# Layer-norm offset moved from GpSimd to the Vector engine, with the first phase's Vector and Scalar work reordered

A Trainium2 kernel in raw Bass, reviewed for correctness before it was run.

## The reference

~~~python
import numpy as np
import jax
import jax.numpy as jnp
def _softmax(x, axis=-1):
    return jax.nn.softmax(x, axis=axis)
def _gelu(x):
    return jax.nn.gelu(x, approximate=True)
def _silu(x):
    return jax.nn.silu(x)
def _sigmoid(x):
    return jax.nn.sigmoid(x)
def _layernorm(x, axis=-1, eps=1e-05):
    m = jnp.mean(x, axis=axis, keepdims=True)
    v = jnp.var(x, axis=axis, keepdims=True)
    return (x - m) / jnp.sqrt(v + eps)
def _scatter_add(tgt, idx, src, axis=0):
    return tgt.at[idx].add(src)
def _segment_sum(src, seg, n):
    return jax.ops.segment_sum(src, seg, n)
kernel_name = 'mk_adj_preln_d2_adj_r2_517814'
def setup_inputs(seed: int=0):
    np.random.seed(seed)
    _w = jnp.asarray
    def _rec_inputs():
        import jax
        import jax.numpy as jnp
        _gk = jax.random.key(seed)
        x = 0.0001732 + 1 * jax.random.normal(jax.random.fold_in(_gk, 1), (5120, 64), jnp.float32)
        _a = jax.random.bernoulli(jax.random.fold_in(_gk, 2), 0.0015625, (5120, 5120))
        _af = _a.astype(jnp.float32)
        _af = _af * jax.random.uniform(jax.random.fold_in(_gk, 3), (5120, 5120), jnp.float32, 0.05, 0.02)
        adj = _af
        return (x, adj)
    x, adj = _rec_inputs()
    def _L0_gnn_setup():
        import jax, jax.numpy as jnp
        import numpy as np
        N_USERS = 2048
        N_ITEMS = 3072
        EMB = 64
        LN_EPS = 1e-05
        key = jax.random.key(seed)
        ks = jax.random.split(key, 10)
        N = N_USERS + N_ITEMS
        ego = jax.random.normal(ks[0], (N, EMB), jnp.float32)
        adj = (jax.random.uniform(ks[1], (N, N), jnp.float32) < 0.01).astype(jnp.float32) * 0.02
        xav = float(np.sqrt(6.0 / (EMB + EMB)))
        W_u = jax.random.uniform(ks[2], (EMB, EMB), jnp.float32, -xav, xav)
        W_i = jax.random.uniform(ks[3], (EMB, EMB), jnp.float32, -xav, xav)
        diag_u = jax.random.uniform(ks[4], (N_USERS,), jnp.float32, 0.99, 1.01)
        diag_i = jax.random.uniform(ks[5], (N_ITEMS,), jnp.float32, 0.99, 1.01)
        par_u = jax.random.uniform(ks[6], (2,), jnp.float32, 0.0, 0.99)
        par_i = jax.random.uniform(ks[7], (2,), jnp.float32, 0.0, 0.99)
        ln_gamma = jnp.ones((EMB,), jnp.float32)
        ln_beta = jnp.zeros((EMB,), jnp.float32)
        return {'ego_embeddings': ego, 'adj': adj, 'W_u': W_u, 'diag_u': diag_u, 'par_u': par_u, 'W_i': W_i, 'diag_i': diag_i, 'par_i': par_i, 'ln_gamma': ln_gamma, 'ln_beta': ln_beta}
    _L0_gnn_all = _L0_gnn_setup()
    _L0_gnn_in = {k: v for k, v in _L0_gnn_all.items() if k in ('W_u', 'diag_u', 'par_u', 'W_i', 'diag_i', 'par_i', 'ln_gamma', 'ln_beta')}
    del _L0_gnn_all
    def _L1_gnn_setup():
        import jax, jax.numpy as jnp
        import numpy as np
        N = 8192
        F = 64
        O = 64
        key = jax.random.key(seed)
        k1, k2, k3 = jax.random.split(key, 3)
        features = jax.random.normal(k1, (N, F), dtype=jnp.float32)
        adj = jax.random.uniform(k2, (N, N), dtype=jnp.float32)
        W = jax.random.normal(k3, (O, 2 * F), dtype=jnp.float32)
        return {'features': features, 'adj': adj, 'W': W}
    _L1_gnn_all = _L1_gnn_setup()
    _L1_gnn_in = {k: v for k, v in _L1_gnn_all.items() if k in ('W',)}
    del _L1_gnn_all
    return {'x': x, 'adj': adj, 'L0_gnn_W_u': _L0_gnn_in['W_u'], 'L0_gnn_diag_u': _L0_gnn_in['diag_u'], 'L0_gnn_par_u': _L0_gnn_in['par_u'], 'L0_gnn_W_i': _L0_gnn_in['W_i'], 'L0_gnn_diag_i': _L0_gnn_in['diag_i'], 'L0_gnn_par_i': _L0_gnn_in['par_i'], 'L0_gnn_ln_gamma': _L0_gnn_in['ln_gamma'], 'L0_gnn_ln_beta': _L0_gnn_in['ln_beta'], 'L1_gnn_W': _L1_gnn_in['W']}
def reference(x, adj, L0_gnn_W_u, L0_gnn_diag_u, L0_gnn_par_u, L0_gnn_W_i, L0_gnn_diag_i, L0_gnn_par_i, L0_gnn_ln_gamma, L0_gnn_ln_beta, L1_gnn_W):
    import jax
    import jax.numpy as jnp
    def _L0_gnn_ref(ego_embeddings, adj, W_u, diag_u, par_u, W_i, diag_i, par_i, ln_gamma, ln_beta):
        import jax, jax.numpy as jnp
        import numpy as np
        N_USERS = 2048
        N_ITEMS = 3072
        EMB = 64
        LN_EPS = 1e-05
        nu = diag_u.shape[0]
        res = ego_embeddings
        ego_u = ego_embeddings[:nu]
        ego_i = ego_embeddings[nu:]
        u = par_u[0] * par_u[1] * (diag_u[:, None] * ego_u @ W_u) + ego_u
        i = par_i[0] * par_i[1] * (diag_i[:, None] * ego_i @ W_i) + ego_i
        e = jnp.concatenate([u, i], axis=0)
        h = adj @ (adj.T @ e)
        mu = jnp.mean(h, axis=-1, keepdims=True)
        var = jnp.var(h, axis=-1, keepdims=True)
        out = (h - mu) * jax.lax.rsqrt(var + LN_EPS) * ln_gamma + ln_beta + res
        return out
    def _L1_gnn_ref(features, adj, W):
        import jax, jax.numpy as jnp
        import numpy as np
        N = 8192
        F = 64
        O = 64
        deg = jnp.sum(adj, axis=1, keepdims=True)
        neigh = adj @ features / (deg + 1.0)
        data = jnp.concatenate([features, neigh], axis=-1)
        return data @ W.T
    h = jnp.maximum(_layernorm(x, axis=-1), 0.0)
    x = x + _L0_gnn_ref(h, adj, L0_gnn_W_u, L0_gnn_diag_u, L0_gnn_par_u, L0_gnn_W_i, L0_gnn_diag_i, L0_gnn_par_i, L0_gnn_ln_gamma, L0_gnn_ln_beta)
    h = jnp.maximum(_layernorm(x, axis=-1), 0.0)
    x = x + _L1_gnn_ref(h, adj, L1_gnn_W)
    return x
_drawn_inputs = setup_inputs
def setup_inputs(seed=0):
    import zlib
    import numpy as np
    out = dict(_drawn_inputs(seed))
    spreads = {'L0_gnn_ln_gamma': (1.0, 0.2), 'L0_gnn_ln_beta': (0.0, 0.1)}
    factors = {}
    for name, (base, spread) in spreads.items():
        noise = np.random.default_rng([zlib.crc32(name.encode()), seed]).standard_normal(out[name].shape)
        drawn = base * np.exp(spread * noise) if base else spread * noise
        out[name] = jnp.asarray(drawn.astype(out[name].dtype))
    for name, factor in factors.items():
        out[name] = (out[name] * factor).astype(out[name].dtype)
    return out
~~~

## The kernel before

This version passed the check below.

~~~python
from contextlib import ExitStack
import concourse.bass as bass
from concourse import mybir
F32 = mybir.dt.float32
F32R = mybir.dt.float32r
BF16 = mybir.dt.bfloat16
ALU = mybir.AluOpType
ACT = mybir.ActivationFunctionType
AX = mybir.AxisListType
P = 128
N = 5120
D = 64
EPS = 1e-5
NT = N // P
BANK = 512
W = 256
CB = W // P
NB = N // W
Y = BANK // P
NU = NT // Y
SLOTS = 10
G = BANK // D
NG = NT // G
UT = 2048 // P
WUI = 0
WBD = WUI + 4 * D
DIAG = WBD + 4 * D
PAR = DIAG + NT
GAM = PAR + 4
BET = GAM + D
SMALL = BET + D
IN_PSUM = [0, 2, 4, 6]
IN_SBUF = [g for g in range(NU) if g not in IN_PSUM]
NS = len(IN_SBUF)
RES = NB - 1
BU = NB - 1
assert NU % SLOTS == 0 and NB % SLOTS == 0 and NU % 2 == 0 and BU % 2 == 1
def build(nc, x, units, units_T, small, out):
    with ExitStack() as ctx:
        def sb(name, shape, dt=F32):
            return ctx.enter_context(nc.sbuf_tensor(name, shape, dt))
        def sem(name):
            return ctx.enter_context(nc.semaphore(name))
        kept = sb("kept", [P, 2, CB, N], F32R)
        nat = sb("nat", [P, SLOTS, Y * W])
        ring = sb("ring", [P, 4, 2, BANK], F32R)
        eg = sb("eg", [P, NT, 2, D], F32R)
        hT = sb("hT", [P, N])
        xr = sb("xr", [P, NT, D])
        tT = sb("tT", [P, W])
        th = sb("th", [P, CB, 2, D], F32R)
        yT = sb("yT", [P, BANK])
        ident = sb("ident", [P, P])
        twoid = sb("twoid", [P, D])
        zeros = sb("zeros", [P, BANK], BF16)
        degp = sb("degp", [P, NT, NB])
        rdeg = sb("rdeg", [P, 3, NT])
        coef = sb("coef", [P, NT])
        parp = sb("parp", [P, 2])
        sm = sb("sm", [P, SMALL])
        eps = sb("eps", [P, 1])
        first = sb("first", [P, 1])
        fb = sb("fb", [P, 2, G, D])
        fT = sb("fT", [P, G // 2, P])
        st = sb("st", [P, 4, G, 6])
        mv = sb("mv", [P, 4, G, 2])
        sd = sb("sd", [P, 4, G])
        rs = sb("rs", [P, 4, G])
        nm = sb("nm", [P, 2, G])
        wui = sm[:, WUI:WBD].rearrange("p (w h d) -> p w h d", w=2, h=2)
        wbd = sm[:, WBD:DIAG].rearrange("p (h m) -> p h m", h=2)
        par = sm[:, PAR:GAM].rearrange("p (w n) -> p w n", w=2)
        gam, bet = sm[:, GAM:BET], sm[:, BET:SMALL]
        h0 = hT[:, 0:NT * D].rearrange("p (k d) -> p k d", d=D)
        hn = hT[:].rearrange("p (c q) -> p c q", c=NG)[:, :, 0:G * D]
        hn = hn.rearrange("p c (y d) -> p c y d", d=D)
        ps = ctx.enter_context(nc.psum_tensor("ps", [P, 8 * BANK], F32))
        ACC, TB, TR = 4, 5, 6
        YG, HB, FB = 2, 5, 7
        BACC, BFIN = 0, 6
        def bank(b, n=BANK):
            return ps[:, b * BANK:b * BANK + n]
        def tiles(b, n=G):
            return bank(b, n * D).rearrange("p (y d) -> p y d", d=D)
        yg = ps[:, YG * BANK:(YG + 2) * BANK].rearrange("p (y m d) -> p y m d", m=2, d=D)
        x_landed = [sem(f"x_landed{g}") for g in range(NG)]
        small_landed = sem("small_landed")
        landed = [sem(f"landed{s}") for s in range(SLOTS)]
        stored = sem("stored")
        consts = sem("consts")
        vec = sem("vec")
        pool_own = sem("pool_own")
        h0_var = sem("h0_var")
        h0_sd = sem("h0_sd")
        h0_ready = sem("h0_ready")
        h0_T = sem("h0_T")
        h0T_ready = sem("h0T_ready")
        hw_done = sem("hw_done")
        ef_ready = sem("ef_ready")
        eh_ready = sem("eh_ready")
        e_ready = sem("e_ready")
        xh_ready = sem("xh_ready")
        xrb_ready = sem("xrb_ready")
        nat_h = sem("nat_h")
        nat_l = sem("nat_l")
        t_summed = sem("t_summed")
        t_copied = sem("t_copied")
        t_turned = sem("t_turned")
        t_high = sem("t_high")
        t_ready = sem("t_ready")
        h_summed = sem("h_summed")
        h_added = sem("h_added")
        h_copied = sem("h_copied")
        piece_T = sem("piece_T")
        piece_h = [sem(f"piece_h{c}") for c in range(CB)]
        piece_l = sem("piece_l")
        h_turned = sem("h_turned")
        hn_var = sem("hn_var")
        hn_sd = sem("hn_sd")
        h_centred = sem("h_centred")
        x2_ready = sem("x2_ready")
        x2_var = sem("x2_var")
        x2_sd = sem("x2_sd")
        x2_rs = sem("x2_rs")
        f_ready = sem("f_ready")
        f_T = sem("f_T")
        fT_ready = sem("fT_ready")
        y_done = sem("y_done")
        gh_ready = sem("gh_ready")
        g_ready = sem("g_ready")
        b_h = sem("b_h")
        b_l = [sem(f"b_l{c}") for c in range(CB)]
        b_used = sem("b_used")
        y_summed = sem("y_summed")
        y_copied = sem("y_copied")
        y_turned = sem("y_turned")
        y_scaled = sem("y_scaled")
        final = sem("final")
        block = ctx.enter_context(nc.Block())
        def landed_a(i, g):
            return (i * (NU // SLOTS) + g // SLOTS + 1) * 16
        def landed_b(r, u):
            per = NB // SLOTS - (u % SLOTS == SLOTS - 1)
            return (NB * NU // SLOTS + r * per + u // SLOTS + 1) * 16
        def rows_of(dram, n):
            return dram[n * P:(n + 1) * P, :] if isinstance(n, int) else dram[bass.ds(n * P, P), :]
        def parts(u, c):
            return ring[:, u % 2 * CB + c]
        def b_units(s):
            us = [u for u in range((s - 2) * 4, (s - 1) * 4) if 0 <= u < BU]
            return [us[n:n + 1] for n in range(4)]
        def h_units(s):
            return range(Y + 4 * s, min(Y + 4 * s + 4, NU))
        def row_groups(engine, steps):
            with engine.Fori(0, (NU - 2) // 2) as m:
                steps(2 * m + 1, 1)
                steps(2 * m + 2, 0)
            steps(NU - 1, 1)
        @block.sync
        def _(sp):
            def load_x(g):
                sp.dma_start(xr[:, g * G:(g + 1) * G, :], x[:, g * G:(g + 1) * G, :]).then_inc(x_landed[g], 16)
            def load_a(i, g):
                if not (isinstance(i, int) and i == 0 and g < SLOTS):
                    sp.wait_ge(piece_T, (i * NU + g - SLOTS + 1) * CB)
                sp.dma_start(nat[:, g % SLOTS], rows_of(units, i * NU + g)).then_inc(landed[g % SLOTS], 16)
            def load_b(r, u):
                if isinstance(r, int) and r == 0 and u < SLOTS:
                    sp.wait_ge(piece_T, (NB * NU + u - SLOTS + 1) * CB)
                else:
                    back = SLOTS if u >= SLOTS else BU if u == SLOTS - 1 else BU - SLOTS
                    for c in range(CB):
                        sp.wait_ge(b_l[c], r * BU + u - back + 1)
                sp.dma_start(nat[:, u % SLOTS], rows_of(units_T, r * BU + u)).then_inc(landed[u % SLOTS], 16)
            load_x(0)
            sp.dma_start(sm[:], small).then_inc(small_landed, 16)
            load_a(0, 0)
            load_x(1)
            load_a(0, 1)
            load_x(2)
            load_a(0, 2)
            load_x(3)
            load_a(0, 3)
            load_x(4)
            for g in range(4, NU):
                load_a(0, g)
            with sp.Fori(1, NB) as i:
                for g in range(NU):
                    load_a(i, g)
            for u in range(BU):
                load_b(0, u)
            with sp.Fori(1, NU) as r:
                for u in range(BU):
                    load_b(r, u)
        @block.gpsimd
        def _(pool):
            nc.gpsimd.memset(ident[:], 0.0).then_inc(pool_own, 1)
            nc.gpsimd.memset(twoid[:], 0.0).then_inc(pool_own, 1)
            nc.gpsimd.memset(zeros[:], 0.0).then_inc(consts, 1)
            nc.gpsimd.memset(eps[:], EPS).then_inc(consts, 1)
            pool.wait_ge(pool_own, 2)
            nc.gpsimd.affine_select(out=ident[:], in_=ident[:], compare_op=ALU.not_equal, fill=1.0, base=0,
                                    pattern=[[-1, P]], channel_multiplier=1).then_inc(consts, 1)
            nc.gpsimd.affine_select(out=twoid[:], in_=twoid[:], compare_op=ALU.not_equal, fill=1.0, base=0,
                                    pattern=[[-1, D]], channel_multiplier=1).then_inc(pool_own, 1)
            pool.wait_ge(pool_own, 3)
            nc.gpsimd.affine_select(out=twoid[:], in_=twoid[:], compare_op=ALU.not_equal, fill=1.0, base=-D,
                                    pattern=[[-1, D]], channel_multiplier=1).then_inc(consts, 1)
            own = 3
            def low(i, g):
                for p in range(2):
                    pool.wait_ge(nat_h, (i * NU + g) * 2 + p + 1)
                    a = (2 * g + p) % 4
                    nc.gpsimd.tensor_tensor(ring[:, a, 1, :],
                                            nat[:, g % SLOTS, p * BANK:(p + 1) * BANK],
                                            ring[:, a, 0, :].bitcast(F32),
                                            ALU.subtract).then_inc(nat_l, 1)
            pool.wait_ge(small_landed, 16)
            low(0, 0)
            low(0, 1)
            for g in range(NG):
                ks = slice(g * G, g * G + G)
                for n in (2 * g + 2, 2 * g + 3):
                    low(n // NU, n % NU)
                pool.wait_ge(xh_ready, g + 1)
                nc.gpsimd.tensor_tensor(xr[:, ks, :], xr[:, ks, :], bet.unsqueeze(1).to_broadcast([P, G, D]),
                                        ALU.add).then_inc(xrb_ready, 1)
            for g in range(2, NU):
                low(1, g)
            with pool.Fori(2, NB) as i:
                for g in range(NU):
                    low(i, g)
            pool.wait_ge(xrb_ready, NG)
            def b_low(u):
                pool.wait_ge(b_h, u * CB + 2)
                nc.gpsimd.tensor_tensor(parts(u, 1)[:, 1, :], nat[:, u % SLOTS, BANK:2 * BANK],
                                        parts(u, 1)[:, 0, :].bitcast(F32), ALU.subtract).then_inc(b_l[1], 1)
            for s in range(NG + 2):
                first, *others = b_units(s)
                for u in first:
                    b_low(u)
                if s < NG:
                    ks = slice(s * G, s * G + G)
                    pool.wait_ge(h_centred, s + 1)
                    nc.gpsimd.tensor_tensor(hn[:, s], hn[:, s], rs[:, s % 2, :].unsqueeze(2).to_broadcast([P, G, D]),
                                            ALU.mult).then_inc(pool_own, 1)
                    pool.wait_ge(pool_own, own + 1)
                    nc.gpsimd.tensor_tensor(hn[:, s], hn[:, s], gam.unsqueeze(1).to_broadcast([P, G, D]),
                                            ALU.mult).then_inc(pool_own, 1)
                    own += 2
                    pool.wait_ge(pool_own, own)
                    nc.gpsimd.tensor_tensor(xr[:, ks, :], xr[:, ks, :], hn[:, s], ALU.add).then_inc(x2_ready, 1)
                for us in others:
                    for u in us:
                        b_low(u)
        @block.tensor
        def _(pe):
            pe.wait_ge(consts, 4)
            pe.wait_ge(small_landed, 16)
            def h0_turn(g):
                pe.wait_ge(h0_ready, g + 1)
                if g >= 1:
                    pe.wait_ge(h0T_ready, g)
                for y in range(G // 2):
                    mm = nc.tensor.transpose(bank(2)[:, y * P:(y + 1) * P], h0[:, g * G + 2 * y:g * G + 2 * y + 2, :],
                                             ident[:])
                mm.then_inc(h0_T, 1)
            def h0_w(g):
                pe.wait_ge(h0T_ready, g + 1)
                if g >= 1:
                    pe.wait_ge(ef_ready, g)
                who = 0 if g * G < UT else 1
                for y in range(G):
                    mm = nc.tensor.matmul(bank(3)[:, y * D:(y + 1) * D], fT[:, y // 2, :], wui[:, who, y % 2, :],
                                          start=True, stop=True)
                mm.then_inc(hw_done, 1)
            def sum_t(i, g):
                n = i * NU + g
                if g == 0 and not (isinstance(i, int) and i == 0):
                    pe.wait_ge(t_copied, i)
                for y in range(Y):
                    if y % 2 == 0:
                        pe.wait_ge(nat_l, n * 2 + y // 2 + 1)
                    a = (2 * g + y // 2) % 4
                    for s in range(2):
                        mm = nc.tensor.matmul(bank(TB, W), eg[:, g * Y + y, :, :], ring[:, a, s, (y % 2) * W:(y % 2 + 1) * W],
                                              start=(g == 0 and y == 0 and s == 0),
                                              stop=(g == NU - 1 and y == Y - 1 and s == 1), skip_group_check=True)
                mm.then_inc(t_summed, 1)
            def turn_t(i):
                pe.wait_ge(t_copied, i + 1)
                if not (isinstance(i, int) and i == 0):
                    pe.wait_ge(h_added, i * NS)
                for c in range(CB):
                    mm = nc.tensor.matmul(bank(ACC)[:, c * D:(c + 1) * D], tT[:, c * P:(c + 1) * P], twoid[:],
                                          start=True, stop=True)
                mm.then_inc(t_turned, 1)
            def sum_h(i, g):
                n = i * NU + g
                pe.wait_ge(piece_l, (n + 1) * CB)
                if g == 0:
                    pe.wait_ge(t_ready, i + 1)
                if g in IN_PSUM:
                    to = bank(IN_PSUM.index(g))
                else:
                    to = bank(ACC)
                    if IN_SBUF.index(g) > 0:
                        pe.wait_ge(h_added, i * NS + IN_SBUF.index(g))
                for c in range(CB):
                    for s in range(2):
                        mm = nc.tensor.matmul(to, th[:, c, :, :], kept[:, s, c, g * BANK:(g + 1) * BANK],
                                              start=(g in IN_SBUF and c == 0 and s == 0),
                                              stop=(g in IN_SBUF and c == CB - 1 and s == 1), skip_group_check=True)
                mm.then_inc(h_summed, 1)
            def turn_unit(i, g):
                n = i * NU + g
                for c in range(CB):
                    if not (isinstance(i, int) and n == 0):
                        pe.wait_ge(piece_l, (n - 1) * CB + c + 1)
                    for y in range(Y):
                        mm = nc.tensor.transpose(bank(TR + c)[:, y * P:(y + 1) * P],
                                                 nat[:, g % SLOTS, y * W + c * P:y * W + (c + 1) * P], ident[:])
                    mm.then_inc(piece_T, 1)
            def block_steps(i):
                for g in range(NU):
                    sum_t(i, g)
                    sum_h(i - 1, g)
                    turn_unit(i, g)
                turn_t(i)
            for g in range(2):
                h0_turn(g)
                h0_w(g)
            for k in range(NG):
                pe.wait_ge(e_ready, k + 1)
                sum_t(0, 2 * k)
                if k + 2 < NG:
                    h0_turn(k + 2)
                turn_unit(0, 2 * k)
                if k + 2 < NG:
                    h0_w(k + 2)
                sum_t(0, 2 * k + 1)
                turn_unit(0, 2 * k + 1)
            turn_t(0)
            pe.wait_ge(ef_ready, NG)
            for b in range(len(IN_PSUM)):
                nc.tensor.matmul(bank(b), zeros[:, 0:P], zeros[:], start=True, stop=False, skip_group_check=True)
            with pe.Fori(1, NB) as i:
                block_steps(i)
            def turn_h(c):
                units = range((c + 1) * G // Y)
                pe.wait_ge(h_copied, len([g for g in units if g in IN_PSUM]))
                pe.wait_ge(h_added, (NB - 1) * NS + len([g for g in units if g in IN_SBUF]))
                if c >= 2:
                    pe.wait_ge(h_centred, c - 1)
                elif c == 1:
                    pe.wait_ge(piece_l, NB * NU * CB)
                for y in range(G):
                    k = c * G + y
                    mm = nc.tensor.matmul(bank(HB + c % 2)[:, y * D:(y + 1) * D], hT[:, k * P:(k + 1) * P], twoid[:],
                                          start=True, stop=True)
                mm.then_inc(h_turned, 1)
            def f_turn(c):
                pe.wait_ge(f_ready, c + 1)
                if c >= 1:
                    pe.wait_ge(fT_ready, c)
                for y in range(G // 2):
                    mm = nc.tensor.transpose(bank(FB)[:, y * P:(y + 1) * P], fb[:, c % 2, 2 * y:2 * y + 2, :], ident[:])
                mm.then_inc(f_T, 1)
            def f_w(c):
                pe.wait_ge(fT_ready, c + 1)
                if c >= 1:
                    pe.wait_ge(g_ready, c)
                else:
                    pe.wait_ge(h_copied, len(IN_PSUM))
                for y in range(G):
                    mm = nc.tensor.matmul(ps[:, YG * BANK + y * P:YG * BANK + (y + 1) * P], fT[:, y // 2, :],
                                          wbd[:, y % 2, :], start=True, stop=True)
                mm.then_inc(y_done, 1)
            def b_sum(r, u, odd=0):
                for c in range(CB):
                    pe.wait_ge(b_l[c], r * BU + u + 1)
                    for s in range(2):
                        mm = nc.tensor.matmul(bank(BACC + odd), eg[:, u * CB + c, :, :], parts(u + odd, c)[:, s, :],
                                              start=(u == 0 and c == 0 and s == 0), stop=False,
                                              skip_group_check=True)
                    mm.then_inc(b_used, 1)
            def b_kept(r, odd=0):
                for c in range(CB):
                    for s in range(2):
                        rows = slice(r * BANK, (r + 1) * BANK) if isinstance(r, int) else bass.ds(r * BANK, BANK)
                        mm = nc.tensor.matmul(bank(BACC + odd), eg[:, RES * CB + c, :, :], kept[:, s, c, rows],
                                              start=False, stop=(c == CB - 1 and s == 1), skip_group_check=True)
                mm.then_inc(y_summed, 1)
            def b_finish(r):
                pe.wait_ge(y_copied, r + 1)
                if not (isinstance(r, int) and r == 0):
                    pe.wait_ge(y_scaled, r)
                for y in range(Y):
                    mm = nc.tensor.matmul(bank(BFIN)[:, y * D:(y + 1) * D], yT[:, y * P:(y + 1) * P], twoid[:],
                                          start=True, stop=True)
                mm.then_inc(y_turned, 1)
            for g in range(Y):
                sum_h(NB - 1, g)
            turn_h(0)
            turn_h(1)
            for s in range(NG + 2):
                b = b_units(s)
                if b[0]:
                    pe.wait_ge(g_ready, s - 1)
                for u in b[0]:
                    b_sum(0, u)
                for g in h_units(s):
                    sum_h(NB - 1, g)
                if 0 <= s - 1 < NG:
                    f_turn(s - 1)
                if s + 2 < NG:
                    turn_h(s + 2)
                if 0 <= s - 1 < NG:
                    f_w(s - 1)
                for u in b[1] + b[2] + b[3]:
                    b_sum(0, u)
            b_kept(0)
            def group_steps(r, odd):
                for u in range(BU):
                    b_sum(r, u, odd)
                    if u == 3:
                        b_finish(r - 1)
                b_kept(r, odd)
            row_groups(pe, group_steps)
            b_finish(NU - 1)
        @block.scalar
        def _(act):
            act.wait_ge(consts, 4)
            def h0_std(g):
                act.wait_ge(h0_var, g + 1)
                nc.scalar.activation(sd[:, g % 2, :], mv[:, g % 2, :, 1], ACT.Sqrt, bias=eps[:]).then_inc(h0_sd, 1)
            def h0T_copy(g):
                act.wait_ge(h0_T, g + 1)
                if g >= 1:
                    act.wait_ge(hw_done, g)
                nc.scalar.copy(fT[:], bank(2).rearrange("p (y r) -> p y r", r=P)).then_inc(h0T_ready, 1)
            def e_high(g):
                act.wait_ge(ef_ready, g + 1)
                nc.scalar.copy(eg[:, g * G:(g + 1) * G, 0, :], fb[:, g % 2, :, :]).then_inc(eh_ready, 1)
            def high(i, g):
                act.wait_ge(landed[g % SLOTS], landed_a(i, g))
                if not (isinstance(i, int) and i == 0 and g < 2):
                    act.wait_ge(t_summed, i * NU + g - 1)
                for y in range(Y):
                    a = (2 * g + y // 2) % 4
                    ins = nc.scalar.activation(ring[:, a, 0, (y % 2) * W:(y % 2 + 1) * W], nat[:, g % SLOTS, y * W:(y + 1) * W],
                                               ACT.Copy, accum_out=degp[:, g * Y + y, bass.ds(i, 1)])
                    if y % 2 == 1:
                        ins.then_inc(nat_h, 1)
            def keep_high(i, g):
                for c in range(0 if isinstance(i, int) and i == 0 else 1, CB):
                    act.wait_ge(piece_T, (i * NU + g) * CB + c + 1)
                    nc.scalar.copy(kept[:, 0, c, g * BANK:(g + 1) * BANK], bank(TR + c)).then_inc(piece_h[c], 1)
            def copy_t(i):
                act.wait_ge(t_summed, (i + 1) * NU)
                if not (isinstance(i, int) and i == 0):
                    act.wait_ge(t_turned, i)
                nc.scalar.copy(tT[:], bank(TB, W)).then_inc(t_copied, 1)
            def t_split(i):
                act.wait_ge(t_turned, i + 1)
                nc.scalar.copy(th[:, :, 0, :], tiles(ACC, CB)).then_inc(t_high, 1)
            def block_steps(i, more=True):
                for g in range(NU):
                    if g < NU - 2:
                        high(i, g + 2)
                    elif more:
                        high(i + 1, g + 2 - NU)
                    if g == NU - 1:
                        copy_t(i)
                    keep_high(i, g)
                t_split(i)
            nc.scalar.activation(first[:], eps[:], ACT.Sqrt)
            h0_std(0)
            h0_std(1)
            h0T_copy(0)
            high(0, 0)
            h0_std(2)
            high(0, 1)
            h0T_copy(1)
            e_high(0)
            h0_std(3)
            e_high(1)
            for k in range(NG):
                if k + 2 < NG:
                    h0T_copy(k + 2)
                for g in (2 * k, 2 * k + 1):
                    high(*((0, g + 2) if g < NU - 2 else (1, g + 2 - NU)))
                    if g == NU - 1:
                        copy_t(0)
                    keep_high(0, g)
                    if g % 2 == 0 and k + 4 < NG:
                        h0_std(k + 4)
                    if g % 2 == 1 and k + 2 < NG:
                        e_high(k + 2)
            t_split(0)
            with act.Fori(1, NB - 1) as i:
                block_steps(i)
            block_steps(NB - 1, more=False)
            def copy_h(g):
                act.wait_ge(h_summed, (NB - 1) * NU + g + 1)
                nc.scalar.copy(hT[:, g * BANK:(g + 1) * BANK], bank(IN_PSUM.index(g))).then_inc(h_copied, 1)
            def std(c, which, have, give):
                act.wait_ge(have, c + 1)
                nc.scalar.activation(sd[:, which, :], mv[:, which, :, 1], ACT.Sqrt, bias=eps[:]).then_inc(give, 1)
            def b_high(r, u, odd=0):
                act.wait_ge(landed[u % SLOTS], landed_b(r, u))
                if isinstance(r, int) and r == 0 and u < 2:
                    act.wait_ge(t_summed, NB * NU)
                for c in range(CB):
                    if not (isinstance(r, int) and r == 0 and u < 2):
                        act.wait_ge(b_used, (r * BU + u - 2) * CB + c + 1)
                    nc.scalar.copy(parts(u + odd, c)[:, 0, :], nat[:, u % SLOTS, c * BANK:(c + 1) * BANK]
                                   ).then_inc(b_h, 1)
            def make_f(c):
                act.wait_ge(x2_rs, c + 1)
                if c >= 2:
                    act.wait_ge(f_T, c - 1)
                for y in range(G):
                    a = nc.scalar.activation(fb[:, c % 2, y, :], xr[:, c * G + y, :], ACT.Relu,
                                             bias=nm[:, c % 2, y:y + 1], scale=rs[:, 2 + c % 2, y:y + 1])
                a.then_inc(f_ready, 1)
            for g in range(Y):
                if g in IN_PSUM:
                    copy_h(g)
            std(0, 0, hn_var, hn_sd)
            for s in range(NG + 2):
                b = b_units(s)
                for u in b[0]:
                    b_high(0, u)
                if 0 <= s - 1 < NG:
                    make_f(s - 1)
                for g in h_units(s):
                    if g in IN_PSUM:
                        copy_h(g)
                for u in b[1]:
                    b_high(0, u)
                if s + 1 < NG:
                    std(s + 1, (s + 1) % 2, hn_var, hn_sd)
                if 0 <= s - 1 < NG:
                    act.wait_ge(f_T, s)
                    if s > 1:
                        act.wait_ge(y_done, s - 1)
                    nc.scalar.copy(fT[:], bank(FB).rearrange("p (y r) -> p y r", r=P)).then_inc(fT_ready, 1)
                for u in b[2]:
                    b_high(0, u)
                if s < NG:
                    std(s, 2 + s % 2, x2_var, x2_sd)
                if 0 <= s - 1 < NG:
                    act.wait_ge(y_done, s)
                    nc.scalar.copy(eg[:, (s - 1) * G:s * G, 0, :], yg[:, :, 1, :]).then_inc(gh_ready, 1)
                for u in b[3]:
                    b_high(0, u)
            def copy_y(r, odd):
                act.wait_ge(y_summed, r + 1)
                if not (isinstance(r, int) and r == 0):
                    act.wait_ge(y_turned, r)
                nc.scalar.copy(yT[:], bank(BACC + odd)).then_inc(y_copied, 1)
            def store(r):
                act.wait_ge(final, r + 1)
                ks = slice(r * Y, (r + 1) * Y) if isinstance(r, int) else bass.ds(r * Y, Y)
                act.dma_start(out[:, ks, :], xr[:, ks, :]).then_inc(stored, 16)
            def group_steps(r, odd):
                for u in range(BU):
                    b_high(r, u, odd)
                    if u == 1:
                        copy_y(r - 1, 1 - odd)
                    if u == 12:
                        store(r - 1)
            row_groups(act, group_steps)
            copy_y(NU - 1, 1)
            store(NU - 1)
            act.wait_ge(stored, 16 * NU)
        @block.vector
        def _(dve):
            own = [0]
            def link(ins):
                own[0] += 1
                ins.then_inc(vec, 1)
                dve.wait_ge(vec, own[0])
            def moments(src, which, give):
                for y in range(G):
                    ins = nc.vector.bn_stats(st[:, which, y, :], src[:, y, :])
                link(ins)
                for y in range(G):
                    ins = nc.vector.bn_aggr(mv[:, which, y, :], st[:, which, y, :])
                ins.then_inc(give, 1)
            def reciprocal(which, have, c):
                dve.wait_ge(have, c + 1)
                link(nc.vector.reciprocal(rs[:, which, :], sd[:, which, :]))
            def h0_moments(g):
                dve.wait_ge(x_landed[g], 16)
                moments(xr[:, g * G:(g + 1) * G, :], g % 2, h0_var)
            def h0_normal(g):
                ks = slice(g * G, (g + 1) * G)
                mean, inv = (a.unsqueeze(2).to_broadcast([P, G, D]) for a in (mv[:, g % 2, :, 0], rs[:, g % 2, :]))
                reciprocal(g % 2, h0_sd, g)
                link(nc.vector.tensor_tensor(h0[:, ks, :], xr[:, ks, :], mean, ALU.subtract))
                nc.vector.scalar_tensor_tensor(out=h0[:, ks, :], in0=h0[:, ks, :], scalar=0.0, in1=inv,
                                               op0=ALU.max, op1=ALU.mult).then_inc(h0_ready, 1)
            def make_e(g):
                ks = slice(g * G, (g + 1) * G)
                dve.wait_ge(hw_done, g + 1)
                dve.wait_ge(h0_ready, g + 1)
                e = fb[:, g % 2, :, :]
                link(nc.vector.tensor_tensor(e, tiles(3), coef[:, ks].unsqueeze(2).to_broadcast([P, G, D]), ALU.mult))
                nc.vector.tensor_tensor(e, e, h0[:, ks, :], ALU.add).then_inc(ef_ready, 1)
            def e_low(g):
                ks = slice(g * G, (g + 1) * G)
                dve.wait_ge(ef_ready, g + 1)
                dve.wait_ge(eh_ready, g + 1)
                nc.vector.tensor_tensor(eg[:, ks, 1, :], fb[:, g % 2, :, :], eg[:, ks, 0, :].bitcast(F32), ALU.subtract
                                        ).then_inc(e_ready, 1)
            def keep_low(i, g):
                to = slice(g * BANK, (g + 1) * BANK)
                for c in range(CB):
                    if c == 0 and not (isinstance(i, int) and i == 0):
                        dve.wait_ge(piece_T, (i * NU + g) * CB + 1)
                        nc.vector.tensor_copy(kept[:, 0, 0, to], bank(TR)).then_inc(piece_h[0], 1)
                    dve.wait_ge(piece_h[c], i * NU + g + 1)
                    nc.vector.tensor_tensor(kept[:, 1, c, to], bank(TR + c), kept[:, 0, c, to].bitcast(F32),
                                            ALU.subtract).then_inc(piece_l, 1)
            def add_h(i, g):
                if g not in IN_SBUF:
                    return
                dve.wait_ge(h_summed, i * NU + g + 1)
                to = hT[:, g * BANK:(g + 1) * BANK]
                if isinstance(i, int) and i == 0:
                    nc.vector.tensor_copy(to, bank(ACC)).then_inc(h_added, 1)
                else:
                    nc.vector.tensor_tensor(to, bank(ACC), to, ALU.add).then_inc(h_added, 1)
            def t_split(i):
                dve.wait_ge(t_high, i + 1)
                nc.vector.tensor_tensor(th[:, :, 1, :], tiles(ACC, CB), th[:, :, 0, :].bitcast(F32), ALU.subtract
                                        ).then_inc(t_ready, 1)
            def block_steps(i):
                for g in range(NU):
                    add_h(i - 1, g)
                    keep_low(i, g)
                t_split(i)
            h0_moments(0)
            h0_moments(1)
            h0_normal(0)
            dve.wait_ge(small_landed, 16)
            link(nc.vector.tensor_tensor(parp[:], par[:, :, 0], par[:, :, 1], ALU.mult))
            nc.vector.tensor_scalar(coef[:, 0:UT], sm[:, DIAG:DIAG + UT], parp[:, 0:1], None, ALU.mult)
            link(nc.vector.tensor_scalar(coef[:, UT:NT], sm[:, DIAG + UT:DIAG + NT], parp[:, 1:2], None, ALU.mult))
            h0_normal(1)
            h0_moments(2)
            make_e(0)
            e_low(0)
            h0_normal(2)
            make_e(1)
            h0_moments(3)
            e_low(1)
            for k in range(NG):
                if k + 3 < NG:
                    h0_normal(k + 3)
                if k + 4 < NG:
                    h0_moments(k + 4)
                keep_low(0, 2 * k)
                if k + 2 < NG:
                    make_e(k + 2)
                keep_low(0, 2 * k + 1)
                if k + 2 < NG:
                    e_low(k + 2)
                ks = slice(k * G, (k + 1) * G)
                nc.vector.tensor_tensor(xr[:, ks, :], xr[:, ks, :], h0[:, ks, :], ALU.add).then_inc(xh_ready, 1)
            t_split(0)
            dve.wait_ge(xrb_ready, NG)
            block_steps(1)
            with dve.Fori(2, NB) as i:
                block_steps(i)
            def b_low(r, u, odd=0):
                for c in range(1 if isinstance(r, int) and r == 0 else CB):
                    dve.wait_ge(b_h, (r * BU + u) * CB + c + 1)
                    nc.vector.tensor_tensor(parts(u + odd, c)[:, 1, :], nat[:, u % SLOTS, c * BANK:(c + 1) * BANK],
                                            parts(u + odd, c)[:, 0, :].bitcast(F32), ALU.subtract).then_inc(b_l[c], 1)
            def x2_factors(c):
                reciprocal(2 + c % 2, x2_sd, c)
                if c >= 2:
                    dve.wait_ge(f_ready, c - 1)
                nc.vector.scalar_tensor_tensor(out=nm[:, c % 2, :], in0=mv[:, 2 + c % 2, :, 0], scalar=-1.0,
                                               in1=rs[:, 2 + c % 2, :], op0=ALU.mult, op1=ALU.mult).then_inc(x2_rs, 1)
            dve.wait_ge(nat_h, NB * NU * 2)
            link(nc.vector.tensor_reduce(rdeg[:, 0, :], degp[:], AX.X, ALU.add))
            link(nc.vector.tensor_scalar(rdeg[:, 1, :], rdeg[:, 0, :], 1.0, None, ALU.add))
            link(nc.vector.reciprocal(rdeg[:, 2, :], rdeg[:, 1, :]))
            for g in range(Y):
                add_h(NB - 1, g)
            def h_moments(c):
                dve.wait_ge(h_turned, c + 1)
                moments(tiles(HB + c % 2), c % 2, hn_var)
            h_moments(0)
            for s in range(NG + 2):
                b = b_units(s)
                if s < NG:
                    reciprocal(s % 2, hn_sd, s)
                    nc.vector.tensor_tensor(hn[:, s], tiles(HB + s % 2),
                                            mv[:, s % 2, :, 0].unsqueeze(2).to_broadcast([P, G, D]),
                                            ALU.subtract).then_inc(h_centred, 1)
                for u in b[0]:
                    b_low(0, u)
                for g in h_units(s):
                    add_h(NB - 1, g)
                if s + 1 < NG:
                    h_moments(s + 1)
                for u in b[1]:
                    b_low(0, u)
                if s < NG:
                    dve.wait_ge(x2_ready, s + 1)
                    moments(xr[:, s * G:(s + 1) * G, :], 2 + s % 2, x2_var)
                for u in b[2]:
                    b_low(0, u)
                if s < NG:
                    x2_factors(s)
                if 0 <= s - 1 < NG:
                    dve.wait_ge(gh_ready, s)
                    ks = slice((s - 1) * G, s * G)
                    nc.vector.tensor_tensor(eg[:, ks, 1, :], yg[:, :, 1, :], eg[:, ks, 0, :].bitcast(F32), ALU.subtract)
                    nc.vector.tensor_tensor(xr[:, ks, :], yg[:, :, 0, :], xr[:, ks, :], ALU.add).then_inc(g_ready, 1)
                for u in b[3]:
                    b_low(0, u)
            dve.wait_ge(b_l[1], BU)
            def finish(r):
                dve.wait_ge(y_turned, r + 1)
                ks = slice(r * Y, (r + 1) * Y) if isinstance(r, int) else bass.ds(r * Y, Y)
                if not (isinstance(r, int) and r == 0):
                    dve.wait_ge(final, r)
                v = fb[:, 0, 0:Y, :]
                nc.vector.tensor_tensor(v, tiles(BFIN, Y), rdeg[:, 2, ks].unsqueeze(2).to_broadcast([P, Y, D]),
                                        ALU.mult).then_inc(y_scaled, 1)
                dve.wait_ge(y_scaled, r + 1)
                nc.vector.tensor_tensor(xr[:, ks, :], v, xr[:, ks, :], ALU.add).then_inc(final, 1)
            def group_steps(r, odd):
                for u in range(BU):
                    b_low(r, u, odd)
                    if u == 8:
                        finish(r - 1)
            row_groups(dve, group_steps)
            finish(NU - 1)
def laid_out(x, adj, L0_gnn_W_u, L0_gnn_diag_u, L0_gnn_par_u, L0_gnn_W_i, L0_gnn_diag_i, L0_gnn_par_i,
             L0_gnn_ln_gamma, L0_gnn_ln_beta, L1_gnn_W):
    import numpy as np
    adj = np.asarray(adj)
    small = np.zeros((P, SMALL), np.asarray(x).dtype)
    for n, w in enumerate((L0_gnn_W_u, L0_gnn_W_i)):
        small[0:D, WUI + 2 * n * D:WUI + (2 * n + 1) * D] = w
        small[D:P, WUI + (2 * n + 1) * D:WUI + (2 * n + 2) * D] = w
    for m in range(2):
        wt = np.asarray(L1_gnn_W)[:, m * D:(m + 1) * D].T
        small[0:D, WBD + m * D:WBD + (m + 1) * D] = wt
        small[D:P, WBD + (2 + m) * D:WBD + (3 + m) * D] = wt
    small[:, DIAG:PAR] = np.concatenate([L0_gnn_diag_u, L0_gnn_diag_i]).reshape(NT, P).T
    small[:, PAR:PAR + 2] = L0_gnn_par_u
    small[:, PAR + 2:GAM] = L0_gnn_par_i
    small[:, GAM:BET] = L0_gnn_ln_gamma
    small[:, BET:SMALL] = L0_gnn_ln_beta
    return {
        "x": np.ascontiguousarray(np.asarray(x).reshape(NT, P, D).transpose(1, 0, 2)),
        "units": np.ascontiguousarray(adj.reshape(NU, Y, P, NB, W).transpose(3, 0, 2, 1, 4)).reshape(NB * NU * P, Y * W),
        "units_T": np.ascontiguousarray(
            adj.reshape(NU, BANK, NB, CB, P)[:, :, :BU].transpose(0, 2, 4, 3, 1)).reshape(NU * BU * P, CB * BANK),
        "small": small,
    }
def kernel(**inputs):
    import numpy as _np
    import concourse.bacc as _bacc
    from concourse import mybir as _mybir
    from concourse.bass_utils import run_bass_kernel_spmd as _run
    nc = _bacc.Bacc("TRN2", target_bir_lowering=False, num_devices=1)
    arrays, args = {}, []
    for name, a in laid_out(**inputs).items():
        arrays[f"in_{name}"] = a
        args.append(nc.dram_tensor(f"in_{name}", a.shape, _mybir.dt.from_np(a.dtype), kind="ExternalInput").ap())
    args.append(nc.dram_tensor("out", (P, NT, D), _mybir.dt.float32, kind="ExternalOutput").ap())
    build(nc, *args)
    r = _run(nc, [arrays], core_ids=[0])
    out = _np.asarray(r.results[0]["out"])
    return _np.ascontiguousarray(out.transpose(1, 0, 2)).reshape(N, D)
~~~

## The change

The first phase used to split the residual: the Vector engine added `h0` into `xr`, then GpSimd added the layer-norm offset `bet`. Both adds now run on the Vector engine in `residual(g)`, placed late in the phase, so GpSimd only computes the low halves of the adjacency units. `xh_ready` goes away and `xrb_ready` is raised by the Vector engine. `keep_low`, `h0_normal`, `h0_moments` and `h0_std` are reordered so that the unit pipeline is served first.

~~~diff
--- before.py
+++ after.py
@@ -98,9 +98,8 @@
         hw_done = sem("hw_done")
         ef_ready = sem("ef_ready")
         eh_ready = sem("eh_ready")
         e_ready = sem("e_ready")
-        xh_ready = sem("xh_ready")
         xrb_ready = sem("xrb_ready")
         nat_h = sem("nat_h")
         nat_l = sem("nat_l")
         t_summed = sem("t_summed")
@@ -214,24 +213,17 @@
                     nc.gpsimd.tensor_tensor(ring[:, a, 1, :],
                                             nat[:, g % SLOTS, p * BANK:(p + 1) * BANK],
                                             ring[:, a, 0, :].bitcast(F32),
                                             ALU.subtract).then_inc(nat_l, 1)
-            pool.wait_ge(small_landed, 16)
             low(0, 0)
             low(0, 1)
-            for g in range(NG):
-                ks = slice(g * G, g * G + G)
-                for n in (2 * g + 2, 2 * g + 3):
-                    low(n // NU, n % NU)
-                pool.wait_ge(xh_ready, g + 1)
-                nc.gpsimd.tensor_tensor(xr[:, ks, :], xr[:, ks, :], bet.unsqueeze(1).to_broadcast([P, G, D]),
-                                        ALU.add).then_inc(xrb_ready, 1)
-            for g in range(2, NU):
-                low(1, g)
+            for n in range(2, 2 * NU):
+                low(n // NU, n % NU)
             with pool.Fori(2, NB) as i:
                 for g in range(NU):
                     low(i, g)
             pool.wait_ge(xrb_ready, NG)
+            pool.wait_ge(small_landed, 16)
             def b_low(u):
                 pool.wait_ge(b_h, u * CB + 2)
                 nc.gpsimd.tensor_tensor(parts(u, 1)[:, 1, :], nat[:, u % SLOTS, BANK:2 * BANK],
                                         parts(u, 1)[:, 0, :].bitcast(F32), ALU.subtract).then_inc(b_l[1], 1)
@@ -492,12 +484,12 @@
                     high(*((0, g + 2) if g < NU - 2 else (1, g + 2 - NU)))
                     if g == NU - 1:
                         copy_t(0)
                     keep_high(0, g)
-                    if g % 2 == 0 and k + 4 < NG:
-                        h0_std(k + 4)
-                    if g % 2 == 1 and k + 2 < NG:
-                        e_high(k + 2)
+                if k + 2 < NG:
+                    e_high(k + 2)
+                if k + 4 < NG:
+                    h0_std(k + 4)
             t_split(0)
             with act.Fori(1, NB - 1) as i:
                 block_steps(i)
             block_steps(NB - 1, more=False)
@@ -614,8 +606,12 @@
                 dve.wait_ge(ef_ready, g + 1)
                 dve.wait_ge(eh_ready, g + 1)
                 nc.vector.tensor_tensor(eg[:, ks, 1, :], fb[:, g % 2, :, :], eg[:, ks, 0, :].bitcast(F32), ALU.subtract
                                         ).then_inc(e_ready, 1)
+            def residual(g):
+                v = xr[:, g * G:(g + 1) * G, :]
+                link(nc.vector.tensor_tensor(v, v, h0[:, g * G:(g + 1) * G, :], ALU.add))
+                nc.vector.tensor_tensor(v, v, bet.unsqueeze(1).to_broadcast([P, G, D]), ALU.add).then_inc(xrb_ready, 1)
             def keep_low(i, g):
                 to = slice(g * BANK, (g + 1) * BANK)
                 for c in range(CB):
                     if c == 0 and not (isinstance(i, int) and i == 0):
@@ -642,10 +638,10 @@
                     add_h(i - 1, g)
                     keep_low(i, g)
                 t_split(i)
             h0_moments(0)
+            h0_normal(0)
             h0_moments(1)
-            h0_normal(0)
             dve.wait_ge(small_landed, 16)
             link(nc.vector.tensor_tensor(parp[:], par[:, :, 0], par[:, :, 1], ALU.mult))
             nc.vector.tensor_scalar(coef[:, 0:UT], sm[:, DIAG:DIAG + UT], parp[:, 0:1], None, ALU.mult)
             link(nc.vector.tensor_scalar(coef[:, UT:NT], sm[:, DIAG + UT:DIAG + NT], parp[:, 1:2], None, ALU.mult))
@@ -657,20 +653,20 @@
             make_e(1)
             h0_moments(3)
             e_low(1)
             for k in range(NG):
+                keep_low(0, 2 * k)
                 if k + 3 < NG:
                     h0_normal(k + 3)
-                if k + 4 < NG:
-                    h0_moments(k + 4)
-                keep_low(0, 2 * k)
                 if k + 2 < NG:
                     make_e(k + 2)
                 keep_low(0, 2 * k + 1)
                 if k + 2 < NG:
                     e_low(k + 2)
-                ks = slice(k * G, (k + 1) * G)
-                nc.vector.tensor_tensor(xr[:, ks, :], xr[:, ks, :], h0[:, ks, :], ALU.add).then_inc(xh_ready, 1)
+                if k + 4 < NG:
+                    h0_moments(k + 4)
+                for g in ([], [], [0], [1, 2], [3, 4])[k]:
+                    residual(g)
             t_split(0)
             dve.wait_ge(xrb_ready, NG)
             block_steps(1)
             with dve.Fori(2, NB) as i:
~~~

## The check

The check is the build for the chip, then a run in the instruction-level simulator with its race detector on. The run must end, and the outputs must be finite and agree with the reference within bounds. The ways it can end:

A. it passes
B. a data race: two accesses to the same memory (SBUF, PSUM or DRAM) that nothing orders, a PSUM bank conflict among them
C. a semaphore race: a wait that different increments can meet, or an increment or clear that is not ordered with a wait and can change what the wait sees
D. deadlock or hang: instructions wait on each other for ever, whether the build finds the cycle, the simulator stops, or the run times out
E. NaN or inf turns up in an output or on the way
F. wrong values: finite, but they differ from the reference by more than the check allows
G. a read of memory that was never written or still holds another tile's data, or an access out of bounds
H. the build refuses the kernel: no space, an operand or instruction that the hardware rules do not allow, or a check of the builder such as low-precision accumulation
I. the chip stops the program with an error

## The review, before the run

Sizes: NG=5, NU=10, G=8, CB=2.

**Deadlock, the main risk.** In trip 0 the Vector engine now runs `keep_low(0,0)`, `h0_normal(3)`, `make_e(2)`, `keep_low(0,1)`, `e_low(2)`, `h0_moments(4)`.
- `keep_low(0,0)` needs `keep_high(0,0)`, which needs `turn_unit(0,0)`. That sits behind `h0_turn(2)` on the tensor engine, which wants `h0_ready` 3. `h0_normal(2)` ran before the loop, so this is met.
- `h0_normal(3)` needs `h0_sd` 4, and `h0_std(3)` is before the Scalar loop.
- `make_e(2)` needs `hw_done` 3. `h0_w(2)` wants `h0T_ready` 3, given by the copy that opens Scalar trip 0, and `ef_ready` 2.
- `keep_low(0,1)` needs `turn_unit(0,1)`, which wants `piece_l` 1 and 2 from `keep_low(0,0)`.
- Scalar ends trip 0 with `e_high(2)` and then `h0_std(4)`. The first wants `ef_ready` 3, already given. The second wants `h0_var` 5 from `h0_moments(4)`, which follows `e_low(2)`, which wants `eh_ready` 3 from `e_high(2)`. The order is acyclic, but would not be with those two Scalar calls swapped.

In trip 1, `h0_normal(4)` wants `h0_sd` 5, given at the end of Scalar trip 0. In trip 2, `h0_turn(4)` wants `h0_ready` 5, given in trip 1. Trips 3 and 4 have only unit work and residuals.

At the start, `h0_normal(0)` now precedes `h0_moments(1)`. Scalar runs `h0_std(0)` first, so `h0_sd` reaches 1 before it blocks on `h0_var` 2.

**Two-deep buffers `st`, `mv`, `sd`, `rs`.** The moments of group g must follow the normalisation of g-2. The new order is m0 n0 m1 n1 m2 n2 m3 n3 m4 n4, so this holds. The wait on `h0_sd` shows that `bn_aggr` and the square root of g-2 are over. The linked operations between uses order the reads of `rs`.

**`fb`.** `make_e(g)` overwrites half g%2 after `e_low(g-2)`, which waited on `eh_ready`. A linked operation stands between each pair: in `h0_normal(2)`, `h0_normal(3)` and `h0_moments(4)`.

**`xr` and `h0`.** `residual(g)` links its first add before the second reads `v`. All five groups run once: `([], [], [0], [1, 2], [3, 4])[k]`. Each follows its own `make_e(g)`, which waited on `h0_ready`. `h0` shares `hT` with the accumulators that `add_h(0, g)` overwrites. `dve.wait_ge(xrb_ready, NG)` still stands before `block_steps(1)`, and both adds are behind that count. GpSimd next touches `xr` after its own `pool.wait_ge(xrb_ready, NG)`.

**Counts.** `xrb_ready` gets five increments from one engine, and both waits ask for 5. No use of `xh_ready` remains. The new links are outside device loops, so `own[0]` matches `vec`.

**GpSimd.** The old code covered units 0 to 11, then 12 to 19. `range(2, 2 * NU)` after the first two covers the same twenty, before `Fori(2, NB)`. Ring reuse is still ordered by `high` waiting on `t_summed` and `low` waiting on `nat_h`. `small_landed` is now awaited just before the section that reads `gam`. The Vector engine waits on it long before it reads `bet`.

**PSUM.** Bank 3 is rewritten only after `ef_ready` g; bank 2 after `h0T_ready` g; the transpose banks after `piece_l`. None of these waits changed. The Trainium skill's page "PSUM — Partial Sum Buffer" makes any two engines on one bank and quadrant a collision. Here Scalar and Vector reads of banks 6 and 7 stay ordered by `piece_h`.

**Build and numerics.** The broadcast of `bet` has the same [P, G, D] shape as before, all operands are fp32 in SBUF, and the add order `(x + h0) + bet` is the same.

The place that deserves the least trust is the end of trip 0, where `e_high(2)`, `h0_std(4)`, `e_low(2)` and `h0_moments(4)` depend on each other across two engines. It closes as traced.

Chances: A 93%, B 2.5%, C 0.5%, D 2%, E 0.3%, F 0.7%, G 0.4%, H 0.4%, I 0.2%.

Forecast: A

## The result

The version passed the check.

## An earlier try

An earlier version of this change deadlocked:

~~~text
DeadlockException: Deadlock detected!
simulate(): machine quiescent with 36 timeline(s) still parked — deadlock:
  core 0 I-2373: parked on SemWait { wait: SyncWait { sync_type: semaphore, id: 120, ant_name: Some("h0_var"), wait_mode: sem_ge_imm, wait_value: Some(5), wait_reg: None }, receive_overhead_ns: 8 }
  core 0 I-2375: parked on DeviceAcquire { device: Engine { engine: Activation, component: WAIT_STAGE }, role: OTHER, parts: DeviceParts { mask: 65535, mode: 0 } }
  core 0 I-3945: parked on SemWait { wait: SyncWait { sync_type: semaphore, id: 141, ant_name: Some("piece_h0"), wait_mode: sem_ge_imm, wait_value: Some(2), wait_reg: None }, receive_overhead_ns: 7 }
  core 0 I-3947: parked on DeviceAcquire { device: Engine { engine: DVE, component: WAIT_STAGE }, role: OTHER, parts: DeviceParts { mask: 65535, mode: 0 } }
  core 0 I-3949: parked on DeviceAcquire { device: Engine { engine: DVE, component: WAIT_STAGE }, role: OTHER, parts: DeviceParts { mask: 65535, mode: 0 } }
  core 0 I-5186: parked on SemWait { wait: SyncWait { sync_type: semaphore, id: 140, ant_name: Some("piece_T"), wait_mode: sem_ge_reg, wait_value: None, wait_reg: Some("SP_tmp_103") }, receive_overhead_ns: 0 }
[cut]
~~~

From that version to this one:

~~~diff
--- before.py
+++ after.py
@@ -485,10 +485,10 @@
                     if g == NU - 1:
                         copy_t(0)
                     keep_high(0, g)
-                    if g % 2 == 0 and k + 4 < NG:
-                        h0_std(k + 4)
-                    if g % 2 == 1 and k + 2 < NG:
-                        e_high(k + 2)
+                if k + 2 < NG:
+                    e_high(k + 2)
+                if k + 4 < NG:
+                    h0_std(k + 4)
             t_split(0)
             with act.Fori(1, NB - 1) as i:
                 block_steps(i)
~~~

## Which parts matter

Each of these was run through the same check:

- the change without its part at lines 102 to 102 (from `xh_ready = sem("xh_ready")`) of the kernel before: passed the check
- the change without its part at lines 234 to 499 (from `def b_low(u):`) of the kernel before: deadlocked ("DeadlockException: Deadlock detected! / simulate(): machine quiescent with 36 timeline(s) still parked — deadlock: /   core 0 I-2372: parked on SemWait { wait: SyncWait { sync_type: semaphore, id: 120, ant_name: Some("h0_var"), wait_mode: sem_ge_imm, wait_value: Some(5), wait_reg: None }, receive_overhead_ns: 8 }")

## Why

**The crossing between Vector and Scalar in trip 0.** This place decided the outcome, and the earlier try shows it failing. Both orders below are for `k = 0`.

- Vector: `keep_low(0, 0)`, `h0_normal(3)`, `make_e(2)`, `keep_low(0, 1)`, `e_low(2)`, `h0_moments(4)`.
- Scalar in the earlier try: `keep_high(0, 0)`, `h0_std(4)`, `high(0, 3)`, `keep_high(0, 1)`, `e_high(2)`.
- Scalar in this version: `keep_high(0, 0)`, `high(0, 3)`, `keep_high(0, 1)`, `e_high(2)`, `h0_std(4)`.

In the earlier try, Scalar stops at `h0_std(4)`, since `act.wait_ge(h0_var, g + 1)` asks for 5. The fifth increment comes from `h0_moments(4)`, which on Vector stands after `keep_low(0, 1)`.

Vector stops at `keep_low(0, 1)`, since `dve.wait_ge(piece_h[c], i * NU + g + 1)` asks for 2 with i=0, g=1. In this phase that increment comes from `keep_high(0, 1)`, which on Scalar stands after `h0_std(4)`. Each engine holds what the other wants.

The message names both ends: `h0_var` with value 5 and `piece_h0` with value 2. In the code only `h0_std(4)` and `keep_low(0, 1)` ask for those numbers. The other visible lines are two waits for the Vector wait stage, one for the Activation wait stage, and one on `piece_T`. They fit followers of the same stop, and the rest of the list is cut.

The kernel before used the same Scalar order safely, because its Vector trip ran `h0_moments(k + 4)` ahead of `keep_low(0, 2 * k)`. The fault therefore came from moving one side only. This version moves `h0_std(k + 4)` behind both `keep_high` calls and behind `e_high(k + 2)`. The only edit between the two versions is on Scalar, so it decides.

The run without the part at lines 234 to 499 restores the old Scalar order and stops on `h0_var` 5 again. That part also holds the moved `pool.wait_ge(small_landed, 16)`, so the run does not test that wait alone.

**`e_high(2)` before `h0_std(4)`.** `h0_moments(4)` follows `e_low(2)`, which waits on `eh_ready` 3 from `e_high(2)`. Swapping the two Scalar calls would close a second cycle, by the code; not run.

**`residual(g)`.** `link(...)` makes Vector wait for the first add before the second reads `v`. The list `([], [], [0], [1, 2], [3, 4])[k]` gives five increments of `xrb_ready`, and both waits ask for `NG`, which is 5. Losing one group would leave those waits unmet; not run.

**`h0` under `hT`.** The only new reader of `h0` is the linked first add, so Vector has already waited for it before `add_h(0, g)` writes `hT`. `dve.wait_ge(xrb_ready, NG)` covers it a second time.

**`st`, `mv`, `sd`, `rs`, indexed by `g % 2` in this phase.** The order is m0 n0 m1 n1 m2 n2 m3 n3 m4 n4. Each moment pass of g follows the normalisation of g-2.

**`xh_ready`.** With the declaration kept, the run passed, so removing it is only tidying.

**Not settled.** No run shown tests the Vector reorder without `residual`, `residual` alone, or GpSimd without its `small_landed` wait. By the code, GpSimd is also behind `xrb_ready`, raised after Vector's own wait on `small_landed`.

## On a chip

The pass leaves a run on a chip open: no hardware result or timing is shown, so whether the reorder gains anything is unknown. The skill page "VectorE: DVE Perf Modes" says back-to-back Vector instructions do not make a read after write safe by themselves, so the semaphore wait inside `link` must stay between the two adds of `residual`. That program order and counts keep trip 0 free of the cycle on a chip too is read from the code.

## The review in hindsight

The forecast was right. The deciding step listed Vector's trip 0 in its new order and placed Scalar's two late calls against it: "Scalar ends trip 0 with `e_high(2)` and then `h0_std(4)`". The review also named this area as the one to trust least, and one end of the earlier deadlock, `h0_std(4)`, is among the calls it named.

Its near miss, "would not be with those two Scalar calls swapped", is a sound reading of the `eh_ready` cycle, but not the cycle that the earlier try hit. That one ran through `keep_low(0, 1)` and `piece_h0`, with `h0_std(4)` standing before `keep_high(0, 1)`. The trace for `keep_low(0,1)` followed only `turn_unit(0,1)` and `piece_l`. It left out the wait on `piece_h[c]`, whose producer is Scalar. In this version that wait is met, so the conclusion stands.

The review rests the reuse of `h0` on `xrb_ready`; the `link` in `residual` already orders it.

## What to carry to other kernels

When work is reordered inside one engine's trip, write the trips of every engine it exchanges semaphores with side by side and check each wait against the place of its producer. An order that was safe on the unchanged engine can become half of a cycle, as `h0_std(4)` before `keep_high(0, 1)` did once `h0_moments(4)` moved behind `keep_low(0, 1)`. In a deadlock report, turn each awaited value back into its loop indices; 5 on `h0_var` and 2 on `piece_h0` were enough to name both ends.
